# A change to a kernel

A Trainium2 kernel in raw Bass. Each change is traced through the code before it is run; then its result is given, and at the end why.

## The inputs

From the reference program:

~~~python
kernel_name = 'mk_xattn_seq_d2_seqx_r4_2b42ea'
~~~

The reference program's inputs, by name, type and shape:

~~~text
x: float32 [16, 256, 512]
ctx_2048: float32 [16, 256, 512]
mask_BxS2_bf1: bool [16, 256]
L0_xattn_ln1_w: float32 [512]
L0_xattn_ln1_b: float32 [512]
L0_xattn_ln2_w: float32 [512]
L0_xattn_ln2_b: float32 [512]
L0_xattn_maa_x: float32 [512]
L0_xattn_maa_w1: float32 [512, 160]
L0_xattn_maa_w2: float32 [5, 32, 512]
L0_xattn_maa_stack: float32 [5, 512]
L0_xattn_time_decay: float32 [512]
L0_xattn_decay_w1: float32 [512, 64]
L0_xattn_decay_w2: float32 [64, 512]
L0_xattn_faaaa: float32 [32, 16]
L0_xattn_Wr: float32 [512, 512]
L0_xattn_Wk: float32 [512, 512]
L0_xattn_Wv: float32 [512, 512]
L0_xattn_Wg: float32 [512, 512]
L0_xattn_Wo: float32 [512, 512]
L0_xattn_gn_w: float32 [512]
L0_xattn_gn_b: float32 [512]
L0_xattn_ffn_maa_k: float32 [512]
L0_xattn_ffn_maa_r: float32 [512]
L0_xattn_ffn_Wk: float32 [512, 512]
L0_xattn_ffn_Wr: float32 [512, 512]
L0_xattn_ffn_Wv: float32 [512, 512]
L1_xattn_ln1_w: float32 [512]
L1_xattn_ln1_b: float32 [512]
L1_xattn_q_w: float32 [512, 512]
L1_xattn_q_b: float32 [512]
L1_xattn_k_w: float32 [512, 512]
L1_xattn_k_b: float32 [512]
L1_xattn_v_w: float32 [512, 512]
L1_xattn_v_b: float32 [512]
L1_xattn_cproj_w: float32 [512, 512]
L1_xattn_cproj_b: float32 [512]
L1_xattn_ln2_w: float32 [512]
L1_xattn_ln2_b: float32 [512]
L1_xattn_fc_w: float32 [512, 2048]
L1_xattn_fc_b: float32 [2048]
L1_xattn_proj_w: float32 [2048, 512]
L1_xattn_proj_b: float32 [512]
~~~

## The kernel

This version passes the check below. Parts that the changes do not touch are left out, as marked.

~~~python
from contextlib import ExitStack
import concourse.bass as bass
from concourse import mybir
F32 = mybir.dt.float32
F32R = mybir.dt.float32r
U8 = mybir.dt.uint8
ALU = mybir.AluOpType
ACT = mybir.ActivationFunctionType
B, T, E = 16, 256, 512
EC = E // 128
TJ = T // 128
S = 16
MAA, NG, DEC = 32, 5, 64
# ... lines 14 to 19 left out
GK, GW, GV, GR, GG = range(NG)
# ... lines 21 to 29 left out
        self.sem, self.names, self.per = sem, names, len(names)
    def count(self, b, name):
        return b * self.per + self.names.index(name) + 1
def later(b):
    return not isinstance(b, int) or b > 0
def build(nc, x, prev1, prev2, s0, ctxt, mask, vec_a, w_a, maa1, maa2, maa2b, dec1, dec2,
          vec_b, vec_m, w_b, fc_b, rows_b, ident, blocks, sel_in, sel_out, scratch, scratch2, out):
    ctx = ExitStack()
    with ctx:
        def sem(name):
            return ctx.enter_context(nc.semaphore(name))
        def steps(name, names):
            return Steps(sem(name), names)
        def sb(c, name, shape, dt=F32):
            return c.enter_context(nc.sbuf_tensor(name, shape, dt))
        W = sb(ctx, "W", [128, 6, EC, E])
        idn = sb(ctx, "idn", [128, 128])
        small = sb(ctx, "small", [128, 24])
        banks = [ctx.enter_context(nc.psum_tensor(f"bank{i}", [128, 512], F32)) for i in range(8)]
# ... lines 49 to 51 left out
        half_gn = sb(ca, "half_gn", [128, 2, EC])
# ... lines 53 to 65 left out
        rstd = sb(ca, "rstd", [128, TJ])
# ... lines 67 to 71 left out
        x5 = sb(ca, "x5", [128, NG, EC, T])
        xx = x5[:, 0]
        seli32 = x5[:, 0:2].rearrange("p g c (h t) -> p (g c h) t", h=2)
# ... lines 75 to 79 left out
        v_ = sb(ca, "v_", [128, EC, T])
# ... lines 81 to 83 left out
        g2 = sb(ca, "g2", [128, EC, T])
# ... lines 85 to 87 left out
        kv = sb(ca, "kv", [128, 2, 2, T])
        st = sb(ca, "st", [128, 2, 2, T + 1])
        rs = sb(ca, "rs", [128, 2, 2, T])
        att = sb(ca, "att", [128, EC, T])
        sq = sb(ca, "sq", [128, EC, T])
# ... lines 93 to 101 left out
        xk = sb(ca, "xk", [128, EC, T])
        xr = sb(ca, "xr", [128, EC, T])
        kk = sb(ca, "kk", [128, EC, T])
        tr = xk[:, :, :].rearrange("p (j a) t -> p j (a t)", a=2)
        def vcol(name, c):
            return va[:, VA.index(name), c:c + 1]
        WR, WK, WV, WG, WO, FWK, FWR, FWV = range(8)
# ... lines 109 to 115 left out
        halves = ["a", "b"]
        cs = range(EC)
        X_PE = steps("X_PE", ["turn_a", "turn_b", "hid"] + [f"mix{g}{h}" for g in range(NG) for h in halves])
        X_ACT = steps("X_ACT", [f"xn{c}" for c in cs] + ["h1", "h2"])
        X_DVE = steps("X_DVE", ["stat", "mean", "norm", "prev", "shift"] + [f"xx{c}" for c in cs]
                      + [f"mix{g}{c}" for g in range(NG) for c in cs])
        X_POOL = steps("X_POOL", ["eps", "rstd"] + [f"x5{g}{h}" for g in range(NG) for h in halves])
        P_PE = steps("P_PE", ["dh"] + [f"{n}{c}" for c in cs for n in ("zk", "vr")])
        P_ACT = steps("P_ACT", ["dh"] + [f"{n}{c}" for c in cs for n in ("ez", "w", "k", "v", "vhi", "r")])
        P_DVE = steps("P_DVE", [f"vlo{c}" for c in cs])
        G_PE = steps("G_PE", ["ga", "gb"])
        G_ACT = steps("G_ACT", ["tha", "thb"])
        G_DVE = steps("G_DVE", ["ga", "gb"])
        qs = range(S // 2)
        NE = S // 2 + 1
        BONUS = NE - 1
        elements = [(c, e) for c in cs for e in range(NE)]
        def shifted(c, e, by):
            n = c * NE + e + by
            return n // NE, n % NE
        S_PE = steps("S_PE", ["v00", "v01"] + [n for c, e in elements for n in
                                               [f"o{c}{e}"] + (["v%d%d" % shifted(c, e, 2)] if shifted(c, e, 2)[0] < EC else [])])
        S_DVE = steps("S_DVE", [n for c, e in elements for n in
                                [f"kv{c}{e}"] + ([f"scan{c}{e}"] if e < BONUS else []) + ([f"ru{c}"] if e == 1 else [])])
        S_POOL = steps("S_POOL", [n for c in cs for q in qs for n in (f"s0{c}{q}", f"rs{c}{q}")])
# ... lines 141 to 147 stand in the diff
                      + ["th0", "th1"])
        K_DVE = steps("K_DVE", ["x10", "x11", "stat", "mean", "norm", "prev", "shift", "xk", "xr"]
                      + [f"{n}{j}" for j in range(TJ) for n in ("rv", "out")])
        K_POOL = steps("K_POOL", ["eps", "rstd"])
        XB, PB, KB, VBK, AB = banks[0:2], banks[2:4], banks[4], banks[5:7], banks[7]
        def sp_x(sp, b):
            if later(b):
                sp.wait_ge(X_DVE.sem, X_DVE.count(b - 1, "prev"))
            if later(b):
                sp.wait_ge(X_PE.sem, X_PE.count(b - 1, "turn_b"))
            sp.dma_start(x_t[:, :, :], x[b].rearrange("(j p) e -> p j e", p=128)).then_inc(x_in, 16)
            sp.dma_start(pr1[:, :], prev1[b]).then_inc(x_in, 16)
        def sp_s0(sp, b):
            if later(b):
                sp.wait_ge(S_POOL.sem, S_POOL.count(b - 1, f"s0{EC - 1}{S // 2 - 1}"))
            if later(b):
                sp.wait_ge(S_DVE.sem, S_DVE.count(b - 1, f"scan{EC - 1}{S // 2 - 1}"))
            sp.dma_start(s0t[:, :, :], s0[b].rearrange("p (c d) -> p c d", c=EC)).then_inc(s0_in, 16)
        def sp_x1(sp, b):
            if later(b):
                sp.wait_ge(K_DVE.sem, K_DVE.count(b - 1, "out1"))
            sp.dma_start(x1[:, :, :], x[b].rearrange("(j p) e -> p j e", p=128)).then_inc(x1_in, 16)
            sp.dma_start(pr2[:, :], prev2[b]).then_inc(x1_in, 16)
        def sp_save(sp, b):
            sp.wait_ge(K_DVE.sem, K_DVE.count(b, "out1"))
            sp.dma_start(scratch[b].rearrange("(j p) e -> p j e", p=128), tr[:, :, :]).then_inc(saved, 16)
        def x_pe1(pe, b):
            pe.wait_ge(X_DVE.sem, X_DVE.count(b, "norm"))
# ... lines 176 to 187 left out
        def x_pe_hid(pe, b):
            pe.wait_ge(X_DVE.sem, X_DVE.count(b, "xx3"))
            pe.wait_ge(X_ACT.sem, X_ACT.count(b, "xn1"))
            for m, (o, n) in enumerate(((0, 128), (T, MAA))):
                for c in cs:
# ... lines 193 to 206 left out
        def x_act1(act, b):
            if later(b):
                act.wait_ge(X_DVE.sem, X_DVE.count(b - 1, "shift"))
            if later(b):
                act.wait_ge(X_POOL.sem, X_POOL.count(b - 1, f"x5{NG - 1}b"))
            for c in cs:
# ... lines 213 to 221 left out
        def x_dve1(dve, b):
# ... lines 223 to 228 left out
            if later(b):
                dve.wait_ge(X_POOL.sem, X_POOL.count(b - 1, "eps"))
# ... lines 231 to 235 left out
        def x_dve_norm(dve, b):
            dve.wait_ge(X_POOL.sem, X_POOL.count(b, "rstd"))
            dve.wait_ge(X_DVE.sem, X_DVE.count(b, "mean"))
            for j in range(TJ):
                last = dve.tensor_scalar(x_t[:, j, :], x_t[:, j, :], mv[:, j, 0:1], rstd[:, j:j + 1],
                                         ALU.subtract, ALU.mult)
            last.then_inc(X_DVE.sem, 1)
        def x_dve_shift(dve, b):
            if later(b):
                dve.wait_ge(X_POOL.sem, X_POOL.count(b - 1, f"x5{NG - 1}b"))
            dve.tensor_copy(xn[:, :, 0], pr1[:, :]).then_inc(X_DVE.sem, 1)
            dve.wait_ge(X_ACT.sem, X_ACT.count(b, "xn3"))
            dve.wait_ge(X_DVE.sem, X_DVE.count(b, "prev"))
            dve.tensor_tensor(sx[:, :, :], xn[:, :, 0:T], xn[:, :, 1:T + 1], ALU.subtract).then_inc(X_DVE.sem, 1)
        def x_dve_xx(dve, b):
            dve.wait_ge(X_DVE.sem, X_DVE.count(b, "shift"))
            if later(b):
                dve.wait_ge(P_PE.sem, P_PE.count(b - 1, f"zk{EC - 1}"))
            for c in cs:
                dve.scalar_tensor_tensor(xx[:, c, :], sx[:, c, :], vcol("maa_x", c), xn[:, c, 1:T + 1],
                                         ALU.mult, ALU.add).then_inc(X_DVE.sem, 1)
        def x_dve2(dve, b, g):
            if g == 0:
                if later(b):
                    dve.wait_ge(P_PE.sem, P_PE.count(b - 1, f"vr{EC - 1}"))
            if g == GG:
                if later(b):
                    dve.wait_ge(G_PE.sem, G_PE.count(b - 1, "gb"))
            for c in cs:
                if c % 2 == 0:
                    dve.wait_ge(X_PE.sem, X_PE.count(b, f"mix{g}{halves[c // 2]}"))
                dve.scalar_tensor_tensor(x5[:, g, c, :], XB[c // 2][:, (c % 2) * T:(c % 2 + 1) * T],
                                         va[:, VA.index("maa_k") + g, c:c + 1], sx[:, c, :],
                                         ALU.add, ALU.mult).then_inc(X_DVE.sem, 1)
        def x_pool1(pool, b):
            if later(b):
                pool.wait_ge(X_DVE.sem, X_DVE.count(b - 1, "norm"))
            if later(b):
                pool.wait_ge(X_POOL.sem, X_POOL.count(b - 1, "rstd"))
            pool.wait_ge(X_DVE.sem, X_DVE.count(b, "mean"))
            alone(pool, passed)
            pool.tensor_scalar(ve[:, :], mv[:, :, 1], 1.0, EPS, ALU.mult, ALU.add).then_inc(X_POOL.sem, 1)
            pool.wait_ge(X_POOL.sem, X_POOL.count(b, "eps"))
            pool.tensor_tensor(rstd[:, :], ve[:, :], mhalf[:, :], ALU.pow).then_inc(X_POOL.sem, 1)
        def x_pool2(pool, b, g):
            for h in range(2):
                pool.wait_ge(X_DVE.sem, X_DVE.count(b, f"mix{g}{2 * h + 1}"))
                pool.tensor_tensor(x5[:, g, 2 * h:2 * h + 2, :], x5[:, g, 2 * h:2 * h + 2, :],
                                   xn[:, 2 * h:2 * h + 2, 1:T + 1], ALU.add).then_inc(X_POOL.sem, 1)
        def project(pe, bank, half, wt, g, c):
            for i in cs:
                last = pe.matmul(bank[:, half * T:(half + 1) * T], W[:, wt, i, c * 128:(c + 1) * 128],
                                 x5[:, g, i, :], start=(i == 0), stop=(i == EC - 1))
            return last
        def p_pe(pe, b, c):
            if c == 0:
                pe.wait_ge(X_POOL.sem, X_POOL.count(b, f"x5{GW}b"))
                if later(b):
                    pe.wait_ge(G_DVE.sem, G_DVE.count(b - 1, "ga"))
                for i in cs:
                    last = pe.matmul(PB[0][0:DEC, 0:T], d1[:, i, :], x5[:, GW, i, :], start=(i == 0), stop=(i == EC - 1))
                last.then_inc(P_PE.sem, 1)
                pe.wait_ge(P_ACT.sem, P_ACT.count(b, "dh"))
            else:
# ... lines 300 to 314 stand in the diff
                    act.wait_ge(P_PE.sem, P_PE.count(b - 1, f"zk{EC - 1}"))
                act.wait_ge(P_PE.sem, P_PE.count(b, "dh"))
                act.activation(dh[:, :], PB[0][0:DEC, 0:T], ACT.Tanh).then_inc(P_ACT.sem, 1)
            if later(b):
                act.wait_ge(S_DVE.sem, S_DVE.count(b - 1, f"scan{c}{S // 2 - 1}"))
            if c:
                act.wait_ge(P_ACT.sem, P_ACT.count(b, f"w{c - 1}"))
            else:
                if later(b):
                    act.wait_ge(P_ACT.sem, P_ACT.count(b - 1, f"w{EC - 1}"))
            act.wait_ge(P_PE.sem, P_PE.count(b, f"zk{c}"))
            act.activation(ez[:, :], PB[0][:, T:2 * T], ACT.Exp, bias=vcol("time_decay", c)).then_inc(P_ACT.sem, 1)
# ... lines 327 to 334 stand in the diff
            if later(b):
                act.wait_ge(P_DVE.sem, P_DVE.count(b - 1, f"vlo{c}"))
            act.activation(vhi[:, c, :], PB[1][:, 0:T], ACT.Copy).then_inc(P_ACT.sem, 1)
# ... lines 338 to 356 stand in the diff
                if later(b):
                    act.wait_ge(G_DVE.sem, G_DVE.count(b - 1, "gb"))
            act.wait_ge(G_PE.sem, G_PE.count(b, f"g{halves[h]}"))
# ... lines 360 to 368 stand in the diff
               .then_inc(G_DVE.sem, 1)
        def value_bank(c, e):
            return VBK[(c * NE + e) % 2]
        def s_values(pe, b, c, e):
            at = shifted(c, e, -2)
            if at[0] >= 0:
                pe.wait_ge(S_DVE.sem, S_DVE.count(b, "kv%d%d" % at))
            else:
                if later(b):
                    pe.wait_ge(S_DVE.sem, S_DVE.count(b - 1, "kv%d%d" % shifted(EC, e, -2)))
            if e == BONUS:
                pe.wait_ge(S_DVE.sem, S_DVE.count(b, f"ru{c}"))
                last = pe.matmul(value_bank(c, e)[:, 0:T], blk[:, 0, :], ru[:, :], start=True, stop=True)
            else:
# ... lines 383 to 391 left out
        def s_pe(pe, b, c, e):
            if e == 0:
                if c:
                    pe.wait_ge(S_ACT.sem, S_ACT.count(b, f"sq{c - 1}"))
                else:
                    if later(b):
                        pe.wait_ge(S_ACT.sem, S_ACT.count(b - 1, f"sq{EC - 1}"))
            if e == BONUS:
                pe.wait_ge(S_DVE.sem, S_DVE.count(b, f"kv{c}{e}"))
# ... lines 401 to 409 left out
        def s_dve(dve, b, c, e):
            if c == 0 and e == 0:
                dve.wait_ge(P_ACT.sem, P_ACT.count(b, f"r{EC - 1}"))
                dve.wait_ge(s0_in, 16 * b + 16)
                if later(b):
                    dve.wait_ge(S_DVE.sem, S_DVE.count(b - 1, f"kv{EC - 1}{BONUS}"))
            dve.wait_ge(S_PE.sem, S_PE.count(b, f"v{c}{e}"))
            if e == BONUS:
# ... lines 418 to 422 left out
                dve.tensor_tensor(zv[:, :], value_bank(c, e)[:, 0:T], v_[:, c, :], ALU.mult).then_inc(S_DVE.sem, 1)
                return
            if e >= 2:
                dve.wait_ge(S_DVE.sem, S_DVE.count(b, f"scan{c}{e - 2}"))
            elif c:
                dve.wait_ge(S_DVE.sem, S_DVE.count(b, f"scan{c - 1}{BONUS - 2 + e}"))
            dve.tensor_tensor(kv[:, e % 2], value_bank(c, e)[:, :].rearrange("p (e t) -> p e t", e=2),
                              k_[:, c, :].unsqueeze(1).broadcast_to([128, 2, T]), ALU.mult)\
               .then_inc(S_DVE.sem, 1)
            dve.wait_ge(S_DVE.sem, S_DVE.count(b, f"kv{c}{e}"))
            if e >= 2:
                dve.wait_ge(S_POOL.sem, S_POOL.count(b, f"rs{c}{e - 2}"))
            elif c:
                dve.wait_ge(S_POOL.sem, S_POOL.count(b, f"rs{c - 1}{BONUS - 2 + e}"))
            else:
                if later(b):
                    dve.wait_ge(S_POOL.sem, S_POOL.count(b - 1, f"rs{EC - 1}{BONUS - 2 + e}"))
            for n in range(2):
                d = 2 * e + n
                last = dve.tensor_tensor_scan(st[:, e % 2, n, 1:T + 1], w_[:, c, :], kv[:, e % 2, n, :],
                                              s0t[:, c, d:d + 1], ALU.mult, ALU.add)
            last.then_inc(S_DVE.sem, 1)
            if e == 1:
                if c:
                    dve.wait_ge(S_PE.sem, S_PE.count(b, f"v{c - 1}{BONUS}"))
                else:
                    if later(b):
                        dve.wait_ge(S_PE.sem, S_PE.count(b - 1, f"v{EC - 1}{BONUS}"))
                dve.scalar_tensor_tensor(ru[:, :], r_[:, c, :], vcol("bonus", c), k_[:, c, :], ALU.mult, ALU.mult)\
                   .then_inc(S_DVE.sem, 1)
        def s_pool(pool, b, c, q):
            if q == BONUS:
# ... lines 455 to 468 left out
            pool.wait_ge(S_DVE.sem, S_DVE.count(b, f"scan{c}{q}"))
            if q >= 2:
                pool.wait_ge(S_PE.sem, S_PE.count(b, f"o{c}{q - 2}"))
            elif c:
                pool.wait_ge(S_PE.sem, S_PE.count(b, f"o{c - 1}{S // 2 - 2 + q}"))
            else:
                if later(b):
                    pool.wait_ge(S_PE.sem, S_PE.count(b - 1, f"o{EC - 1}{S // 2 - 2 + q}"))
            pool.tensor_tensor(rs[:, q % 2], st[:, q % 2, :, 0:T],
                               r_[:, c, :].unsqueeze(1).broadcast_to([128, 2, T]), ALU.mult)\
                .then_inc(S_POOL.sem, 1)
        def s_act(act, b, c, e):
            if e < BONUS:
                return
            if c == 0:
# ... lines 484 to 496 stand in the diff
            pe.wait_ge(S_ACT.sem, S_ACT.count(b, f"sq{2 * h + 1}"))
            for c in (2 * h, 2 * h + 1):
                last = pe.matmul(KB[:, (c % 2) * T:(c % 2 + 1) * T], blk[:, 2, :], sq[:, c, :],
                                 start=True, stop=True)
            last.then_inc(N_PE.sem, 1)
        def n_act(act, b, h):
# ... lines 503 to 533 stand in the diff
            else:
                pe.wait_ge(K_DVE.sem, K_DVE.count(b, "norm"))
            for c in (2 * h, 2 * h + 1):
                for j in range(TJ):
# ... lines 538 to 573 stand in the diff
                    act.wait_ge(K_DVE.sem, K_DVE.count(b - 1, "xr"))
            act.wait_ge(K_PE.sem, K_PE.count(b, f"turn_{halves[h]}"))
# ... lines 576 to 582 stand in the diff
            kh = kk[:, 2 * h:2 * h + 2, :]
            act.wait_ge(K_PE.sem, K_PE.count(b, f"fk{halves[h]}"))
# ... lines 585 to 594 stand in the diff
            dve.tensor_tensor(x1[:, j, :], x1[:, j, :], KB[:, :], ALU.add).then_inc(K_DVE.sem, 1)
        def k_dve_stat(dve, b):
            dve.wait_ge(K_DVE.sem, K_DVE.count(b, "x11"))
            for j in range(TJ):
                last = dve.bn_stats(stat2[:, j, :], x1[:, j, :])
            last.then_inc(K_DVE.sem, 1)
            dve.wait_ge(K_DVE.sem, K_DVE.count(b, "stat"))
            alone(dve, passed)
            for j in range(TJ):
                last = dve.bn_aggr(mv2[:, j, :], stat2[:, j, :])
            last.then_inc(K_DVE.sem, 1)
        def k_dve_norm(dve, b):
            dve.wait_ge(K_DVE.sem, K_DVE.count(b, "mean"))
            dve.wait_ge(K_POOL.sem, K_POOL.count(b, "rstd"))
            for j in range(TJ):
                last = dve.tensor_scalar(xl[:, j, :], x1[:, j, :], mv2[:, j, 0:1], rstd2[:, j:j + 1],
                                         ALU.subtract, ALU.mult)
            last.then_inc(K_DVE.sem, 1)
        def k_dve2(dve, b):
            dve.tensor_copy(xn2[:, :, 0], pr2[:, :]).then_inc(K_DVE.sem, 1)
            dve.wait_ge(K_DVE.sem, K_DVE.count(b, "prev"))
            dve.wait_ge(K_ACT.sem, K_ACT.count(b, "xn3"))
            dve.tensor_tensor(sx2, xn2[:, :, 0:T], xn2[:, :, 1:T + 1], ALU.subtract).then_inc(K_DVE.sem, 1)
            dve.wait_ge(K_DVE.sem, K_DVE.count(b, "shift"))
            if later(b):
                dve.wait_ge(K_PE.sem, K_PE.count(b - 1, "fr1"))
            if later(b):
                dve.wait_ge(saved, 16 * b)
            for name, dst in (("ffn_maa_k", xk), ("ffn_maa_r", xr)):
                for c in cs:
# ... lines 625 to 631 stand in the diff
               .then_inc(K_DVE.sem, 1)
            dve.wait_ge(K_DVE.sem, K_DVE.count(b, f"rv{j}"))
            dve.scalar_tensor_tensor(tr[:, j, :], tr[:, j, :], 0.5, x1[:, j, :], ALU.mult, ALU.add)\
               .then_inc(K_DVE.sem, 1)
        def k_pool(pool, b):
            if later(b):
                pool.wait_ge(K_DVE.sem, K_DVE.count(b - 1, "norm"))
            pool.wait_ge(K_DVE.sem, K_DVE.count(b, "mean"))
            alone(pool, passed)
            pool.tensor_scalar(ve2[:, :], mv2[:, :, 1], 1.0, EPS, ALU.mult, ALU.add).then_inc(K_POOL.sem, 1)
            pool.wait_ge(K_POOL.sem, K_POOL.count(b, "eps"))
# ... lines 643 to 657 stand in the diff
                if name in p and (not isinstance(b, int) or 0 <= b < B):
                    p[name](eng, b, *more)
            do("s0", 0)
            do("x", 2)
            do("x1", -1)
            for slot in range(-1, len(elements) + lag):
                if 0 <= slot < len(elements):
                    do("S", 0, *elements[slot])
                for name, ahead, *more in SLOTS.get(slot - lag, ()):
                    do(name, ahead, *more)
            for name, ahead, *more in TAIL:
                do(name, ahead, *more)
        def phase_a(eng, p, lag=0):
            def do(name, b, *more):
                if name in p:
                    p[name](eng, b, *more)
            for b in range(2):
                do("x", b)
                for name in ("X_stat", "X_norm", "X_turn", "X_shift"):
                    do(name, b)
# ... lines 678 to 691 stand in the diff
            round_a(eng, p, 0, lag)
            round_a(eng, p, 1, lag)
# ... lines 694 to 704 stand in the diff
        def end_a(eng):
            for s in a_done:
                eng.wait_ge(s.sem, B * s.per)
            eng.wait_ge(saved, 16 * B)
        ca.close()
        cb = ctx.enter_context(ExitStack())
        WQH = sb(cb, "WQH", [128, 4, EC, E], F32R)
        WQL = sb(cb, "WQL", [128, 4, EC, E], F32R)
        vb = sb(cb, "vb", [128, len(VB), EC])
        rows = sb(cb, "rows", [128, 2, E])
        mhalf_b = sb(cb, "mhalf_b", [128, TJ])
        h_in = sb(cb, "h_in", [128, TJ, E])
        cx = sb(cb, "cx", [128, EC, T])
        cxh = sb(cb, "cxh", [128, EC, T], F32R)
# ... lines 719 to 753 left out
        L_ACT = steps("L_ACT", ["cxh"] + [f"{n}{c}" for c in cs for n in ("hn", "hnh")]
                      + ["k0", "k1", "q0", "q1", "k2", "k3", "q2", "q3"])
        L_DVE = steps("L_DVE", ["stat", "mean", "norm", "cxl", "hnl", "mask"])
        V_PE = steps("V_PE", ["v1", "v0"])
        V_DVE = steps("V_DVE", ["v1", "v0"])
        L_POOL = steps("L_POOL", ["eps", "rstd"])
# ... lines 760 to 769 left out
        C_ACT = steps("C_ACT", [f"{n}_{h}" for h in halves for n in ("aot", "aoh")])
# ... lines 771 to 784 left out
        def l_pe(pe, b):
            pe.wait_ge(L_DVE.sem, L_DVE.count(b, "norm"))
# ... lines 787 to 794 left out
        def l_pe_qk(pe, b, slot, c):
# ... lines 796 to 800 left out
            for i in cs:
                wc = slice(c * 128, (c + 1) * 128)
# ... lines 803 to 806 left out
        def l_pe_v(pe, b, j, half):
            if half == 0:
                pe.wait_ge(L_ACT.sem, L_ACT.count(b, f"{'qk'[j]}3"))
            for c in (2 * half, 2 * half + 1):
                tok = slice(j * 128, (j + 1) * 128)
                last = thirds(pe, LB[j][:, :], cxh[:, c, tok], cxl[:, c, tok], WQH[:, 2, c, :], WQL[:, 2, c, :],
                              c == 0, c == EC - 1)
            if half:
# ... lines 815 to 820 left out
        def l_act_turn(act, b):
# ... lines 822 to 825 left out
            for c in cs:
                act.wait_ge(L_PE.sem, L_PE.count(b, f"turn_{halves[c // 2]}"))
# ... lines 828 to 830 left out
        def l_act_qk(act, b, slot, h):
            if later(b):
                act.wait_ge(A_PE.sem, A_PE.count(b - 1, f"s{8 * h + 7}"))
            act.wait_ge(L_PE.sem, L_PE.count(b, f"{'qk'[slot]}_{halves[h]}"))
# ... lines 835 to 851 left out
        def l_dve_norm(dve, b):
            dve.wait_ge(L_DVE.sem, L_DVE.count(b, "mean"))
            dve.wait_ge(L_POOL.sem, L_POOL.count(b, "rstd"))
            for j in range(TJ):
                last = dve.tensor_scalar(h_in[:, j, :], h_in[:, j, :], bmv[:, j, 0:1], brstd[:, j:j + 1],
                                         ALU.subtract, ALU.mult)
# ... lines 858 to 870 left out
        def l_dve_mask(dve, b):
            if later(b):
                dve.wait_ge(A_DVE.sem, A_DVE.count(b - 1, f"m{AH - 1}"))
            dve.tensor_scalar(mneg[:, :], mk8[:, :], 0.0, MASKED, ALU.is_equal, ALU.mult).then_inc(L_DVE.sem, 1)
        def l_dve_v(dve, b, j, half):
            if half == 0:
# ... lines 877 to 881 left out
            dve.tensor_tensor(vt[:, j, :], LB[j][:, :], rows[:, 0, :], ALU.add).then_inc(V_DVE.sem, 1)
        def l_pool(pool, b):
            if later(b):
                pool.wait_ge(L_DVE.sem, L_DVE.count(b - 1, "norm"))
            pool.wait_ge(L_DVE.sem, L_DVE.count(b, "mean"))
            alone(pool, passed)
            pool.tensor_scalar(bve[:, :], bmv[:, :, 1], 1.0, EPS, ALU.mult, ALU.add).then_inc(L_POOL.sem, 1)
# ... lines 889 to 892 left out
        def a_pe(pe, b, h):
# ... lines 894 to 923 left out
            if h >= OUT:
# ... lines 925 to 929 left out
                if n % (AH // 2) == 0:
                    if later(b):
                        pe.wait_ge(C_ACT.sem, C_ACT.count(b - 1, f"aoh_{halves[c // 2]}"))
# ... lines 933 to 936 left out
        def a_dve(dve, b, h):
            if h < AH:
# ... lines 939 to 947 left out
                for j in range(TJ):
                    last = dve.tensor_tensor_reduce(out=sc[:, h % NSC, j, :], in0=SB[h % 2][:, j * T:(j + 1) * T],
                                                    in1=mneg[:, :], scale=1.0, scalar=MASKED, op0=ALU.add, op1=ALU.max,
# ... lines 951 to 955 left out
                dve.tensor_scalar(nmx[:, h % 2, :], mx[:, h % 2, :], -SCALE, None, ALU.mult).then_inc(A_DVE.sem, 1)
            if 1 <= h <= AH:
                n = h - 1
                dve.wait_ge(A_ACT.sem, A_ACT.count(b, f"e{n}"))
                dve.reciprocal(rden[:, n % 2, :], den[:, n % 2, :]).then_inc(A_DVE.sem, 1)
                dve.wait_ge(A_DVE.sem, A_DVE.count(b, f"r{n}"))
                for j in range(TJ):
                    last = dve.tensor_scalar(sc[:, n % NSC, j, :], sc[:, n % NSC, j, :], rden[:, n % 2, j:j + 1], None,
                                             ALU.mult)
# ... lines 965 to 983 left out
        def c_pe_out(pe, b, j, half):
            if half == 0:
# ... lines 986 to 989 left out
            for c in (2 * half, 2 * half + 1):
                tok = slice(j * 128, (j + 1) * 128)
                last = thirds(pe, CB[:, :], aoh[:, c, tok], aol[:, c, tok], WQH[:, 3, c, :], WQL[:, 3, c, :],
                              c == 0, c == EC - 1)
            if half:
                last.then_inc(C_PE.sem, 1)
        def c_dve_low(dve, b, h):
            if later(b):
                dve.wait_ge(C_PE.sem, C_PE.count(b - 1, "c1"))
            dve.wait_ge(C_ACT.sem, C_ACT.count(b, f"aoh_{halves[h]}"))
            half = slice(2 * h, 2 * h + 2)
            dve.tensor_tensor(aol[:, half, :], aot[:, half, :], aoh[:, half, :].bitcast(F32), ALU.subtract)\
               .then_inc(C_DVE.sem, 1)
        def c_dve_hid(dve, b, j, half):
            if half == 0:
# ... lines 1005 to 1008 left out
            dve.tensor_tensor(hb[:, j, :], CB[:, :], hb[:, j, :], ALU.add).then_inc(C_DVE.sem, 1)
# ... lines 1010 to 1017 left out
        def c_pool(pool, b):
            pool.wait_ge(hb_in, 16 * b + 16)
            pool.tensor_tensor(hb[:, :, :], hb[:, :, :], rows[:, 1, :].unsqueeze(1).broadcast_to([128, TJ, E]), ALU.add)\
# ... lines 1021 to 1030 left out
        def round_b(eng, p, i, lag):
            def do(name, ahead, *more):
                b = i + ahead
                if name in p and (not isinstance(b, int) or 0 <= b < B):
                    p[name](eng, b, *more)
            do("hc", 1)
            do("hb", -1)
            for slot in range(AH + OUT + lag):
                if slot < AH + OUT:
                    do("A", 0, slot)
                for name, ahead, *more in B_SLOTS.get(slot - lag, ()):
                    do(name, ahead, *more)
        def phase_b(eng, p, lag=0):
            def do(name, b, *more):
                if name in p:
                    p[name](eng, b, *more)
            for name, *more in (("hc",), ("L_stat",), ("L_norm",), ("L_cx",), ("L_turn",), ("L_low",), ("L_qk", 1, 0), ("L_qk", 1, 1),
                                ("E_qk", 1, 0), ("L_qk", 0, 0), ("L_qk", 0, 1), ("E_qk", 0, 0), ("L_qk", 1, 2),
                                ("L_qk", 1, 3), ("E_qk", 1, 1), ("L_qk", 0, 2), ("L_qk", 0, 3), ("E_qk", 0, 1), ("L_mask",)):
                do(name, 0, *more)
            round_b(eng, p, 0, lag)
            round_b(eng, p, 1, lag)
            with eng.Fori(2, B - 1) as i:
                round_b(eng, p, i, lag)
            round_b(eng, p, B - 1, lag)
            for name, *more in (("hb",), ("C_low", 1), ("C_hb",), ("C_out", 0, 0), ("C_out", 0, 1),
                                ("C_out", 1, 0), ("C_out", 1, 1), ("hid",)):
                do(name, B - 1, *more)
        b_done = [V_PE, V_DVE, L_PE, L_ACT, L_DVE, L_POOL, A_PE, A_ACT, A_DVE, C_PE, C_DVE, C_ACT, C_POOL]
        def end_b(eng):
            for s in b_done:
                eng.wait_ge(s.sem, B * s.per)
            eng.wait_ge(hid_out, 16 * B)
# ... lines 1064 to 1095 left out
        M_ACT = steps("M_ACT", [f"y{c}" for c in cs])
        M_DVE = steps("M_DVE", ["stat", "mean", "norm"])
        M_POOL = steps("M_POOL", ["eps", "rstd"])
# ... lines 1099 to 1127 left out
        def m_pool(pool, b):
            if later(b):
                pool.wait_ge(M_DVE.sem, M_DVE.count(b - 1, "norm"))
            pool.wait_ge(M_DVE.sem, M_DVE.count(b, "mean"))
            alone(pool, passed)
            pool.tensor_scalar(mve[:, :], mmv[:, :, 1], 1.0, EPS, ALU.mult, ALU.add).then_inc(M_POOL.sem, 1)
            pool.wait_ge(M_POOL.sem, M_POOL.count(b, "eps"))
            pool.tensor_tensor(mrstd[:, :], mve[:, :], mhalf_m[:, :], ALU.pow).then_inc(M_POOL.sem, 1)
        def m_dve_norm(dve, b):
            dve.wait_ge(M_DVE.sem, M_DVE.count(b, "mean"))
            dve.wait_ge(M_POOL.sem, M_POOL.count(b, "rstd"))
            for j in range(TJ):
                last = dve.tensor_scalar(hm[:, j, :], hm[:, j, :], mmv[:, j, 0:1], mrstd[:, j:j + 1],
                                         ALU.subtract, ALU.mult)
            last.then_inc(M_DVE.sem, 1)
        def m_pe(pe, b):
            pe.wait_ge(M_DVE.sem, M_DVE.count(b, "norm"))
# ... lines 1145 to 1152 left out
        def m_act(act, b):
            if later(b):
                act.wait_ge(Y_DVE.sem, Y_DVE.count(b - 1, "low"))
            for c in cs:
                act.wait_ge(M_PE.sem, M_PE.count(b, f"turn_{halves[c // 2]}"))
# ... lines 1158 to 1167 left out
        def f_pe(pe, b, c):
# ... lines 1169 to 1175 left out
            q, wc = c // 4, slice((c % 4) * 128, (c % 4 + 1) * 128)
            for i in cs:
# ... lines 1178 to 1200 left out
        def o_pe(pe, b, c):
# ... lines 1202 to 1205 left out
            for j in range(TJ):
                tok = slice(j * 128, (j + 1) * 128)
# ... lines 1208 to 1210 left out
        def o_pool(pool, b):
            pool.wait_ge(hp_in, 16 * b + 16)
            pool.tensor_tensor(hp[:, :, :], hp[:, :, :], pbias[:, :].unsqueeze(1).broadcast_to([128, TJ, E]), ALU.add)\
                .then_inc(O_POOL.sem, 1)
        def o_dve(dve, b):
            dve.wait_ge(O_PE.sem, O_PE.count(b, f"o{FC - 1}"))
            dve.wait_ge(O_POOL.sem, O_POOL.count(b, "hp"))
            for j in range(TJ):
                dve.tensor_tensor(hp[:, j, :], PRB[j][:, :], hp[:, j, :], ALU.add).then_inc(O_DVE.sem, 1)
# ... lines 1220 to 1227 left out
        def round_c(eng, p, i):
            def do(name, ahead, *more):
                b = i + ahead
                if name in p and (not isinstance(b, int) or 0 <= b < B):
                    p[name](eng, b, *more)
            for c in fs:
                do("F", 0, c)
                if c >= OLAG:
                    do("O", 0, c - OLAG)
                for name, ahead in C_SLOTS.get(c, ()):
                    do(name, ahead)
            do("Y", 1)
            for c in range(FC - OLAG, FC):
                do("O", 0, c)
            do("out", 0)
# ... lines 1243 to 1260 left out
        def sp_first_b(sp, b):
            sp.wait_ge(G_PE.sem, G_PE.count(b, "gb"))
# ... lines 1263 to 1265 left out
        def _(sp):
# ... lines 1267 to 1284 left out
            sp.wait_ge(stored, 16 * B)
        @block.scalar
        def _(act):
# ... lines 1288 to 1293 left out
            for n in QKVO:
                act.activation(WQH[:, n], W[:, n], ACT.Copy).then_inc(split_hi, 1)
# ... lines 1296 to 1299 left out
            for n in range(8):
                if n == 6:
                    act.wait_ge(m_in2, 32)
                act.activation(WMH[:, n], W[:, RAW_AT[n]], ACT.Copy).then_inc(msplit_hi, 1)
# ... lines 1304 to 1306 left out
        def _(dve):
# ... lines 1308 to 1320 left out
            for n, w in enumerate(QKVO):
                dve.wait_ge(split_hi, n + 1)
                dve.tensor_tensor(WQL[:, w], W[:, w], WQH[:, w].bitcast(F32), ALU.subtract).then_inc(split_lo, 1)
# ... lines 1324 to 1417 left out
~~~

## The check

Each version is built for the chip and then run in the instruction-level simulator with its race detector on. The run must end, and the outputs must be finite and agree with the reference within bounds. A version can fail by a data race, a semaphore race, a deadlock, NaN or inf, wrong values, a read of memory that it has not written, or a refusal by the build. The simulator fills memory that was never written with NaN and refuses most reads of bytes that still belong to an earlier tile.

## Change 1, to the kernel above

~~~diff
--- before.py
+++ after.py
@@ -141,7 +141,7 @@
         S_ACT = steps("S_ACT", [n for c in cs for n in (f"att{c}", f"sq{c}")])
         N_PE = steps("N_PE", [f"var{h}" for h in halves])
         N_ACT = steps("N_ACT", [f"sd{h}" for h in halves])
-        N_DVE = steps("N_DVE", [f"{n}{h}" for h in halves for n in ("rstd", "norm", "affine", "gate")])
+        N_DVE = steps("N_DVE", [f"{n}{c}" for c in cs for n in ("rstd", "norm", "affine", "gate")])
         K_PE = steps("K_PE", ["wo0", "wo1", "turn_a", "turn_b"] + [f"fk{h}" for h in halves]
                      + ["fr0", "fr1", "fv0", "fv1"])
         K_ACT = steps("K_ACT", [f"xn{c}" for c in cs] + [f"{n}{h}" for h in halves for n in ("relu", "kk")]
@@ -300,15 +300,19 @@
                 pe.wait_ge(P_ACT.sem, P_ACT.count(b, f"k{c - 1}"))
             pe.matmul(PB[0][:, T:2 * T], d2[:, c * 128:(c + 1) * 128], dh[:, :], start=True, stop=True)
             project(pe, PB[0], 0, WK, GK, c).then_inc(P_PE.sem, 1)
-        def p_pe_vr(pe, b, c):
+        def p_pe_vr(pe, b, c, u):
+            if u:
+                if c == 0:
+                    pe.wait_ge(X_POOL.sem, X_POOL.count(b, f"x5{GR}b"))
+                project(pe, PB[1], 1, WR, GR, c).then_inc(P_PE.sem, 1)
+                return
             if c:
                 pe.wait_ge(P_ACT.sem, P_ACT.count(b, f"r{c - 1}"))
             else:
-                pe.wait_ge(X_POOL.sem, X_POOL.count(b, f"x5{GR}b"))
+                pe.wait_ge(X_POOL.sem, X_POOL.count(b, f"x5{GV}b"))
                 if later(b):
                     pe.wait_ge(G_DVE.sem, G_DVE.count(b - 1, "gb"))
             project(pe, PB[1], 0, WV, GV, c)
-            project(pe, PB[1], 1, WR, GR, c).then_inc(P_PE.sem, 1)
         def p_act(act, b, c):
             if c == 0:
                 if later(b):
@@ -327,8 +331,12 @@
             act.wait_ge(P_ACT.sem, P_ACT.count(b, f"ez{c}"))
             act.activation(w_[:, c, :], ez[:, :], ACT.Exp, scale=-1.0).then_inc(P_ACT.sem, 1)
             act.activation(k_[:, c, :], PB[0][:, 0:T], ACT.Copy).then_inc(P_ACT.sem, 1)
-        def p_act_vr(act, b, c):
+        def p_act_vr(act, b, c, u):
+            if u == 0:
+                return
             act.wait_ge(P_PE.sem, P_PE.count(b, f"vr{c}"))
+            if later(b):
+                act.wait_ge(S_DVE.sem, S_DVE.count(b - 1, f"kv{c}{BONUS}"))
             act.activation(v_[:, c, :], PB[1][:, 0:T], ACT.Copy).then_inc(P_ACT.sem, 1)
             if later(b):
                 act.wait_ge(S_PE.sem, S_PE.count(b - 1, f"v{c}{S // 2 - 1}"))
@@ -338,19 +346,25 @@
             if later(b):
                 act.wait_ge(S_POOL.sem, S_POOL.count(b - 1, f"rs{c}{S // 2 - 1}"))
             act.activation(r_[:, c, :], PB[1][:, T:2 * T], ACT.Copy).then_inc(P_ACT.sem, 1)
-        def p_dve(dve, b, c):
+        def p_dve(dve, b, c, u):
+            if u == 0:
+                return
             dve.wait_ge(P_ACT.sem, P_ACT.count(b, f"vhi{c}"))
             if later(b):
                 dve.wait_ge(S_PE.sem, S_PE.count(b - 1, f"v{c}{S // 2 - 1}"))
             dve.tensor_tensor(vlo[:, c, :], v_[:, c, :], vhi[:, c, :].bitcast(F32), ALU.subtract)\
                .then_inc(P_DVE.sem, 1)
-        def g_pe(pe, b, h):
+        def g_pe(pe, b, h, u):
+            if u:
+                project(pe, PB[h], 1, WG, GG, 2 * h + 1).then_inc(G_PE.sem, 1)
+                return
             pe.wait_ge(P_ACT.sem, P_ACT.count(b, f"{'kr'[h]}{EC - 1}"))
             if h == 0:
                 pe.wait_ge(X_POOL.sem, X_POOL.count(b, f"x5{GG}b"))
             project(pe, PB[h], 0, WG, GG, 2 * h)
-            project(pe, PB[h], 1, WG, GG, 2 * h + 1).then_inc(G_PE.sem, 1)
-        def g_act(act, b, h):
+        def g_act(act, b, h, u):
+            if u == 0:
+                return
             if h:
                 act.wait_ge(G_DVE.sem, G_DVE.count(b, "ga"))
             else:
@@ -360,9 +374,8 @@
             act.activation(th[:, :, :], PB[h][:, :].rearrange("p (c t) -> p c t", c=2), ACT.Tanh, scale=0.5)\
                .then_inc(G_ACT.sem, 1)
         def g_dve(dve, b, h):
-            if h == 0:
-                if later(b):
-                    dve.wait_ge(N_DVE.sem, N_DVE.count(b - 1, "gateb"))
+            if later(b):
+                dve.wait_ge(N_DVE.sem, N_DVE.count(b - 1, f"gate{2 * h + 1}"))
             dve.wait_ge(G_ACT.sem, G_ACT.count(b, f"th{halves[h]}"))
             dve.scalar_tensor_tensor(g2[:, 2 * h:2 * h + 2, :], th[:, :, :], 1.0,
                                      PB[h][:, :].rearrange("p (c t) -> p c t", c=2), ALU.add, ALU.mult)\
@@ -484,13 +497,16 @@
                 if later(b):
                     act.wait_ge(K_PE.sem, K_PE.count(b - 1, "wo1"))
                 if later(b):
-                    act.wait_ge(N_DVE.sem, N_DVE.count(b - 1, "normb"))
+                    act.wait_ge(N_DVE.sem, N_DVE.count(b - 1, f"norm{EC - 1}"))
             act.wait_ge(S_PE.sem, S_PE.count(b, f"o{c}{BONUS}"))
             act.activation(att[:, c, :], AB[:, 0:T], ACT.Copy).then_inc(S_ACT.sem, 1)
             act.activation(sq[:, c, :], AB[:, 0:T], ACT.Square).then_inc(S_ACT.sem, 1)
         def n_pe(pe, b, h):
             if later(b):
-                pe.wait_ge(K_DVE.sem, K_DVE.count(b - 1, f"rv{h}"))
+                if h:
+                    pe.wait_ge(K_DVE.sem, K_DVE.count(b - 1, "rv1"))
+                else:
+                    pe.wait_ge(K_ACT.sem, K_ACT.count(b - 1, "th1"))
             else:
                 if h:
                     pe.wait_ge(N_ACT.sem, N_ACT.count(b, "sda"))
@@ -503,31 +519,29 @@
             act.wait_ge(N_PE.sem, N_PE.count(b, f"var{halves[h]}"))
             act.activation(sq[:, 2 * h:2 * h + 2, :], KB[:, :].rearrange("p (c t) -> p c t", c=2), ACT.Sqrt,
                            bias=small[:, 0:1]).then_inc(N_ACT.sem, 1)
-        def n_dve(dve, b, h):
-            x, half = halves[h], slice(2 * h, 2 * h + 2)
-            dve.wait_ge(N_ACT.sem, N_ACT.count(b, f"sd{x}"))
-            dve.reciprocal(sq[:, half, :], sq[:, half, :]).then_inc(N_DVE.sem, 1)
-            dve.wait_ge(N_DVE.sem, N_DVE.count(b, f"rstd{x}"))
-            dve.tensor_tensor(att[:, half, :], att[:, half, :], sq[:, half, :], ALU.mult).then_inc(N_DVE.sem, 1)
-            dve.wait_ge(N_DVE.sem, N_DVE.count(b, f"norm{x}"))
-            for c in (2 * h, 2 * h + 1):
-                last = dve.tensor_scalar(att[:, c, :], att[:, c, :], half_gn[:, 0, c:c + 1], half_gn[:, 1, c:c + 1],
-                                         ALU.mult, ALU.add)
-            last.then_inc(N_DVE.sem, 1)
-            dve.wait_ge(N_DVE.sem, N_DVE.count(b, f"affine{x}"))
-            if h == 0:
-                dve.wait_ge(G_DVE.sem, G_DVE.count(b, "gb"))
-            dve.tensor_tensor(att[:, half, :], att[:, half, :], g2[:, half, :], ALU.mult).then_inc(N_DVE.sem, 1)
-        def k_pe_wo(pe, b, j):
-            if j:
-                pe.wait_ge(K_DVE.sem, K_DVE.count(b, "x10"))
-            else:
-                pe.wait_ge(N_DVE.sem, N_DVE.count(b, "gateb"))
-                pe.wait_ge(N_ACT.sem, N_ACT.count(b, "sdb"))
-            for c in cs:
+        def n_dve(dve, b, c):
+            dve.wait_ge(N_ACT.sem, N_ACT.count(b, f"sd{halves[c // 2]}"))
+            dve.reciprocal(sq[:, c, :], sq[:, c, :]).then_inc(N_DVE.sem, 1)
+            dve.wait_ge(N_DVE.sem, N_DVE.count(b, f"rstd{c}"))
+            dve.tensor_tensor(att[:, c, :], att[:, c, :], sq[:, c, :], ALU.mult).then_inc(N_DVE.sem, 1)
+            dve.wait_ge(N_DVE.sem, N_DVE.count(b, f"norm{c}"))
+            dve.tensor_scalar(att[:, c, :], att[:, c, :], half_gn[:, 0, c:c + 1], half_gn[:, 1, c:c + 1],
+                              ALU.mult, ALU.add).then_inc(N_DVE.sem, 1)
+            dve.wait_ge(N_DVE.sem, N_DVE.count(b, f"affine{c}"))
+            dve.wait_ge(G_DVE.sem, G_DVE.count(b, "gb"))
+            dve.tensor_tensor(att[:, c, :], att[:, c, :], g2[:, c, :], ALU.mult).then_inc(N_DVE.sem, 1)
+        def k_pe_wo(pe, b, j, u):
+            if u == 0:
+                if j:
+                    pe.wait_ge(K_DVE.sem, K_DVE.count(b, "x10"))
+                else:
+                    pe.wait_ge(N_DVE.sem, N_DVE.count(b, f"gate{EC - 1}"))
+                    pe.wait_ge(N_ACT.sem, N_ACT.count(b, "sdb"))
+            for c in (2 * u, 2 * u + 1):
                 last = pe.matmul(KB[:, :], att[:, c, j * 128:(j + 1) * 128], W[:, WO, c, :],
                                  start=(c == 0), stop=(c == EC - 1))
-            last.then_inc(K_PE.sem, 1)
+            if u:
+                last.then_inc(K_PE.sem, 1)
         def k_pe2(pe, b, h):
             if h:
                 pe.wait_ge(K_ACT.sem, K_ACT.count(b, "xn1"))
@@ -538,36 +552,42 @@
                     o = (c % 2) * T + j * 128
                     last = pe.transpose(KB[:, o:o + 128], xl[:, j, c * 128:(c + 1) * 128], idn[:, :])
             last.then_inc(K_PE.sem, 1)
-        def k_pe_fk(pe, b, h):
-            if h:
-                pe.wait_ge(K_ACT.sem, K_ACT.count(b, "relua"))
-            else:
-                pe.wait_ge(K_DVE.sem, K_DVE.count(b, "xk"))
-                pe.wait_ge(K_ACT.sem, K_ACT.count(b, "xn3"))
-            for c in (2 * h, 2 * h + 1):
-                for i in cs:
-                    last = pe.matmul(KB[:, (c % 2) * T:(c % 2 + 1) * T], W[:, FWK, i, c * 128:(c + 1) * 128],
-                                     xk[:, i, :], start=(i == 0), stop=(i == EC - 1))
-            last.then_inc(K_PE.sem, 1)
-        def k_pe_fr(pe, b, j):
-            if j == 0:
-                pe.wait_ge(K_DVE.sem, K_DVE.count(b, "xr"))
-            pe.wait_ge(K_ACT.sem, K_ACT.count(b, "relub" if j == 0 else "th0"))
-            for c in cs:
+        def k_pe_fk(pe, b, h, u):
+            if u == 0:
+                if h:
+                    pe.wait_ge(K_ACT.sem, K_ACT.count(b, "relua"))
+                else:
+                    pe.wait_ge(K_DVE.sem, K_DVE.count(b, "xk"))
+                    pe.wait_ge(K_ACT.sem, K_ACT.count(b, "xn3"))
+            c = 2 * h + u
+            for i in cs:
+                last = pe.matmul(KB[:, u * T:(u + 1) * T], W[:, FWK, i, c * 128:(c + 1) * 128],
+                                 xk[:, i, :], start=(i == 0), stop=(i == EC - 1))
+            if u:
+                last.then_inc(K_PE.sem, 1)
+        def k_pe_fr(pe, b, j, u):
+            if u == 0:
+                if j == 0:
+                    pe.wait_ge(K_DVE.sem, K_DVE.count(b, "xr"))
+                pe.wait_ge(K_ACT.sem, K_ACT.count(b, "relub" if j == 0 else "th0"))
+            for c in (2 * u, 2 * u + 1):
                 last = pe.matmul(KB[:, :], xr[:, c, j * 128:(j + 1) * 128], Wf[:, 0, c, :],
                                  start=(c == 0), stop=(c == EC - 1))
-            last.then_inc(K_PE.sem, 1)
-        def k_pe_fv(pe, b, j):
-            if j == 0:
-                pe.wait_ge(K_ACT.sem, K_ACT.count(b, "th1"))
-            else:
-                pe.wait_ge(K_DVE.sem, K_DVE.count(b, "rv0"))
-                if not isinstance(b, int) or b < B - 1:
-                    pe.wait_ge(N_ACT.sem, N_ACT.count(b + 1, "sda"))
-            for c in cs:
+            if u:
+                last.then_inc(K_PE.sem, 1)
+        def k_pe_fv(pe, b, j, u):
+            if u == 0:
+                if j:
+                    pe.wait_ge(K_DVE.sem, K_DVE.count(b, "rv0"))
+                else:
+                    pe.wait_ge(K_ACT.sem, K_ACT.count(b, "th1"))
+                    if not isinstance(b, int) or b < B - 1:
+                        pe.wait_ge(N_ACT.sem, N_ACT.count(b + 1, "sda"))
+            for c in (2 * u, 2 * u + 1):
                 last = pe.matmul(KB[:, :], kk[:, c, j * 128:(j + 1) * 128], Wf[:, 1, c, :],
                                  start=(c == 0), stop=(c == EC - 1))
-            last.then_inc(K_PE.sem, 1)
+            if u:
+                last.then_inc(K_PE.sem, 1)
         def k_act1(act, b, h):
             if h == 0:
                 if later(b):
@@ -576,7 +596,9 @@
             for c in (2 * h, 2 * h + 1):
                 act.activation(xn2[:, c, 1:T + 1], KB[:, (c % 2) * T:(c % 2 + 1) * T], ACT.Identity,
                                bias=vcol("ln2_b", c), scale=vcol("ln2_w", c)).then_inc(K_ACT.sem, 1)
-        def k_act_fk(act, b, h):
+        def k_act_fk(act, b, h, u):
+            if u == 0:
+                return
             if h == 0:
                 if later(b):
                     act.wait_ge(K_PE.sem, K_PE.count(b - 1, "fv1"))
@@ -585,10 +607,14 @@
             act.activation(kh, KB[:, :].rearrange("p (c t) -> p c t", c=2), ACT.Relu).then_inc(K_ACT.sem, 1)
             act.wait_ge(K_ACT.sem, K_ACT.count(b, f"relu{halves[h]}"))
             act.activation(kh, kh, ACT.Square).then_inc(K_ACT.sem, 1)
-        def k_act_fr(act, b, j):
+        def k_act_fr(act, b, j, u):
+            if u == 0:
+                return
             act.wait_ge(K_PE.sem, K_PE.count(b, f"fr{j}"))
             act.activation(tr[:, j, :], KB[:, :], ACT.Tanh, scale=0.5).then_inc(K_ACT.sem, 1)
-        def k_dve_wo(dve, b, j):
+        def k_dve_wo(dve, b, j, u):
+            if u == 0:
+                return
             if j == 0:
                 dve.wait_ge(x1_in, 32 * b + 32)
             dve.wait_ge(K_PE.sem, K_PE.count(b, f"wo{j}"))
@@ -625,7 +651,9 @@
                     last = dve.scalar_tensor_tensor(dst[:, c, :], sx2[:, c, :], vcol(name, c), xn2[:, c, 1:T + 1],
                                                     ALU.mult, ALU.add)
                 last.then_inc(K_DVE.sem, 1)
-        def k_dve_fv(dve, b, j):
+        def k_dve_fv(dve, b, j, u):
+            if u == 0:
+                return
             dve.wait_ge(K_ACT.sem, K_ACT.count(b, f"th{j}"))
             dve.wait_ge(K_PE.sem, K_PE.count(b, f"fv{j}"))
             dve.scalar_tensor_tensor(tr[:, j, :], tr[:, j, :], 1.0, KB[:, :], ALU.add, ALU.mult)\
@@ -643,15 +671,21 @@
             pool.tensor_tensor(rstd2[:, :], ve2[:, :], mhalf[:, :], ALU.pow).then_inc(K_POOL.sem, 1)
         LAG = 2
         SLOTS = {
-            -1: [("X_mix", 1, 0)], 0: [("wo", -1, 0)], 2: [("X_mix", 1, 1)], 3: [("wo", -1, 1)], 4: [("k_stat", -1)],
-            5: [("X_mix", 1, 2), ("k_norm", -1)], 6: [("P_zk", 1, 0)], 7: [("k_turn", -1, 0)],
-            8: [("X_mix", 1, 3), ("k_turn", -1, 1)], 9: [("k_shift", -1)], 10: [("X_mix", 1, 4)], 11: [("fk", -1, 0)],
-            12: [("P_vr", 1, 0)], 14: [("fk", -1, 1)], 16: [("P_zk", 1, 1)], 18: [("P_vr", 1, 1), ("X_stat", 2)],
-            20: [("fr", -1, 0), ("X_norm", 2)], 22: [("X_turn", 2)], 23: [("fr", -1, 1)], 24: [("X_shift", 2)],
-            25: [("P_zk", 1, 2)], 27: [("P_vr", 1, 2)], 28: [("fv", -1, 0)], 29: [("N", 0, 0)], 31: [("N_out", 0, 0)], 32: [("fv", -1, 1)], 34: [("save", -1)],
+            -1: [("G", 0, 0, 0), ("N_out", -1, 2)], 0: [("G", 0, 0, 1), ("N_out", -1, 3)], 1: [("G", 0, 1, 0)],
+            2: [("G", 0, 1, 1), ("G_out", 0, 0)], 3: [("X_mix", 1, 0), ("G_out", 0, 1)], 4: [("wo", -1, 0, 0)],
+            5: [("wo", -1, 0, 1)], 6: [("wo", -1, 1, 0)], 7: [("wo", -1, 1, 1)], 8: [("X_mix", 1, 1)],
+            9: [("k_stat", -1), ("X_mix", 1, 2)], 10: [("P_zk", 1, 0)], 11: [("X_mix", 1, 3), ("k_norm", -1)],
+            12: [("P_vr", 1, 0, 0)], 13: [("X_mix", 1, 4), ("k_turn", -1, 0)], 14: [("k_turn", -1, 1)],
+            15: [("P_vr", 1, 0, 1), ("k_shift", -1)], 16: [("fk", -1, 0, 0)], 17: [("fk", -1, 0, 1)],
+            18: [("P_zk", 1, 1)], 19: [("fk", -1, 1, 0)], 20: [("fk", -1, 1, 1)], 21: [("P_vr", 1, 1, 0)],
+            22: [("P_vr", 1, 1, 1)], 23: [("fr", -1, 0, 0)], 24: [("fr", -1, 0, 1), ("X_stat", 2)],
+            25: [("fr", -1, 1, 0)], 26: [("fr", -1, 1, 1), ("X_norm", 2)], 27: [("P_zk", 1, 2)], 28: [("N", 0, 0)],
+            29: [("P_vr", 1, 2, 0), ("X_turn", 2)], 30: [("N_out", 0, 0)], 31: [("P_vr", 1, 2, 1), ("X_shift", 2)],
+            32: [("fv", -1, 0, 0)], 33: [("fv", -1, 0, 1), ("N_out", 0, 1)], 34: [("fv", -1, 1, 0)],
+            35: [("fv", -1, 1, 1)],
         }
-        TAIL = [("P_zk", 1, 3), ("X_xx", 2), ("P_vr", 1, 3), ("N", 0, 1), ("X_hid", 2), ("S_begin", 1),
-                ("G", 1, 0), ("G", 1, 1), ("N_out", 0, 1), ("G_out", 1, 0), ("G_out", 1, 1)]
+        TAIL = [("P_zk", 1, 3), ("X_xx", 2), ("P_vr", 1, 3, 0), ("P_vr", 1, 3, 1), ("N", 0, 1), ("S_begin", 1),
+                ("X_hid", 2), ("save", -1)]
         def round_a(eng, p, i, lag):
             def do(name, ahead, *more):
                 b = i + ahead
@@ -678,14 +712,12 @@
                 if b:
                     for c in cs:
                         do("P_zk", 0, c)
-                        do("P_vr", 0, c)
+                        do("P_vr", 0, c, 0)
+                        do("P_vr", 0, c, 1)
                 do("X_xx", b)
                 do("X_hid", b)
                 if b:
                     do("S_begin", 0)
-                    for h in range(2):
-                        do("G", 0, h)
-                        do("G_out", 0, h)
                 else:
                     for g in range(NG):
                         do("X_mix", 0, g)
@@ -694,11 +726,17 @@
             with eng.Fori(2, B - 2) as i:
                 round_a(eng, p, i, lag)
             round_a(eng, p, B - 2, lag)
-            do("first_b", B - 1)
             round_a(eng, p, B - 1, lag)
             do("x1", B - 1)
+            do("first_b", B - 1)
+            do("N_out", B - 1, 2)
+            do("N_out", B - 1, 3)
             for name, *more in (("wo", 0), ("wo", 1), ("k_stat",), ("k_norm",), ("k_turn", 0), ("k_turn", 1), ("k_shift",),
                                 ("fk", 0), ("fk", 1), ("fr", 0), ("fr", 1), ("fv", 0), ("fv", 1), ("save",)):
+                if name in ("wo", "fk", "fr", "fv"):
+                    do(name, B - 1, *more, 0)
+                    do(name, B - 1, *more, 1)
+                    continue
                 do(name, B - 1, *more)
         a_done = [X_PE, X_ACT, X_DVE, X_POOL, P_PE, P_ACT, P_DVE, G_PE, G_ACT, G_DVE, S_PE, S_DVE, S_POOL,
                   S_ACT, N_PE, N_ACT, N_DVE, K_PE, K_ACT, K_DVE, K_POOL]
~~~

### Trace

1. The hunks, in order.
 - `N_DVE` goes from steps per half to steps per chunk c.
 - `p_pe_vr`, `p_act_vr` and `p_dve` gain a unit `u`; the V projection (PB[1] half 0) and the R projection (half 1) split over two slots. A `kv{c}{BONUS}` wait is added before `v_`.
 - `g_pe` and `g_act` split by `u`. `g_dve` waits `gate{2h+1}` for `g2`.
 - `s_act` waits `norm3`. `n_pe` h=0 waits `th1` in place of `rv0`, on KB.
 - `n_dve` works per chunk on `att` and `sq`. `wo`, `fk`, `fr` and `fv` split on KB; the `sda` wait moves to `fv` j=0.
 - SLOTS and TAIL are rewritten; G moves into round b, and N_out 2 and 3 into round b+1.
 - The prologue loses G; the epilogue gains N_out 2 and 3; `first_b` moves later.

2. `N_DVE` counts. The list is rstd0, norm0, affine0, gate0, rstd1 and so on, 16 per batch. DVE issues N_out(0,0) at slot 30, (0,1) at 33, then (-1,2) at -1 and (-1,3) at 0 of the next round, so counts rise in list order. The first trip drops b=-1; the last batch gets 2 and 3 in the epilogue. Total 16·16. Agrees.

3. P_PE and G_PE counts. The V unit does not increment; zk and vr alternate: dh, zk0 (slot 10), vr0 (15), zk1 (18), vr1 (22), zk2 (27), vr2 (31), zk3 and vr3 (TAIL). That is the list order. G increments only at u=1: ga, then gb.

4. Does a split accumulation meet a foreign `start` in its bank? On KB: wo occupies 4-7, turns 13-14, fk 16-20, fr 23-26, N(0,0) 28, fv 32-35, N(0,1) TAIL. No other KB writer lies between a u=0 and its u=1. In PB[1] the V group is complete before R starts; the Trainium skill's PSUM page says `first_mm` clears bits, not data, so V's finished sum stays.

5. Can N(0,0) overwrite KB too early? Its wait `K_ACT.count(b - 1, "th1")` covers the Tanh that last reads KB. fv j=0 then waits `N_ACT.count(b + 1, "sda")`, which covers the Sqrt's read; N(0,1) waits `rv1`. Closed by these three lines.

6. Is `att` or `sq` overwritten while N_out 2 and 3 of b-1 still run? ACT's att0 is behind `wo1` and `norm3`; `wo0` is behind `gate3`, which is after all affine and gate work. Closed. For `g2`, h=0 waits gate1 and h=1 waits gate3 of b-1, the last readers of those halves.

7. Is `x5[GG]` overwritten before the late G reads it? X_mix(1,4) at slot 13 has `G_PE.count(b - 1, "gb")` in `x_dve2`; gb is issued at slot 2. PB[0] and PB[1] wait ga and gb of b-1 before P. Closed. `v_` has its new kv wait, and `xk` as `tr` is guarded by `saved >= 16*b`, with the save in the previous TAIL.

8. Queue order must now be run for cycles. `round_a` emits the S element at slot and the fill of `SLOTS.get(slot - lag)`; `LAG = 2`. The lines that hand lag to each engine are left out. The default 0 fits PE, which produces, and LAG fits its consumers.

9. Early places with DVE at lag 2. PE's wo(-1,1,0) at slot 6 waits x10, issued by DVE at slot 7. DVE's S(7) needs v07, which PE issued at slot 5, and rs05, which needs o03. No cycle. X_mix 2 on PE slot 9 waits DVE slot 10's mix 1; S(10) there needs v11 (PE slot 8) and v08. No cycle. fv j=1 at PE slot 34 waits rv0 at DVE slot 35, whose S(35) needs v38 from PE slot 33. No cycle on the printed waits.

10. fk at slot 16. PE does S(16) = element (1,7), then `pe.wait_ge(K_DVE.sem, K_DVE.count(b, "xk"))`. xk comes from k_shift, slot 15, so DVE slot 17. In that entry `("P_vr", 1, 0, 1)` precedes k_shift, so DVE first does `p_dve`, which waits `vhi0`. With ACT lagged, vhi0 is in ACT slot 17, after S(17). Element 17 is (1,8), BONUS: `act.wait_ge(S_PE.sem, S_PE.count(b, f"o{c}{BONUS}"))` waits o18. PE issues o18 in slot 17, behind the fk wait. PE → DVE → ACT → PE closes.

11. Is it a single accident? fr at slot 25: PE waits `th0`. th0 belongs to fr(-1,0,1), slot 24, so ACT slot 26 if lagged, after S(26) = (2,8), which waits o28. PE issues o28 in slot 26, behind the slot 25 wait. A second cycle, between two queues only. The earlier plan had fr at 20 and 23 with Tanh at ACT slot 22, where S is (2,4) and does nothing: no cycle.

12. Does the cycle vanish without ACT lag? At lag 0 ACT does vhi0 in slot 15 and th0 in slot 24, both before its bonus waits, and neither cycle closes. The earlier spacing (fk 11 then 14, fr 20 then 23, N 29 then fv 32) puts each ACT consumer at lag 2 one slot ahead of the next PE wait, which suits a lagged ACT but does not prove it.

13. Prologue and epilogue. G for batch 0 runs in round 0 after X_mix 0 and P 0; X_mix(1,0) then waits vr3(0). The epilogue runs N_out 2 and 3 before wo, and `first_b` still waits gb. These close.

14. Weighing. Memory ordering and counts hold; the riskiest new access, N(0,0) into KB, is closed by the `th1` wait. What stands is the queue cycle at slots 16 and 25 of rounds with b-1 ≥ 0, certain if ACT carries LAG. The forecast is a deadlock, with the unseen lag argument as the doubt.

Verdict before the run: it deadlocks (chance of passing: 43 in 100).

### Result

The version passed the check.

## Why change 1 passed

A near version failed with a data race:

~~~text
RaceCondition: Single-core race (core 0)
WRITE(v_) without proper synchronization with prior op READ(v_) which is DVE instruction #160, but this WRITE is only synchronized with DVE instructions through #159.
Prior Instruction I-2315 : DVE TensorTensor wait:S[S_PE]>=37 out=[dt.float32@zv_set:[[256, 128], [1, 256]]] in=[dt.float32@bank5_set:[[512, 128], [1, 256]], dt.float32@v__set+512:[[1024, 128], [1, 256]]] op=AluOpType.mult  update:S[S_DVE]++1
Current Instruction I-462 : ACT Activation wait:S[P_PE]>=16 out=[dt.float32@v__set+512:[[1024, 128], [1, 256]]] in=[dt.float32@bank3_set:[[512, 128], [1, 256]], 0, 1, 0] func=ActivationFunctionType.Copy  update:S[P_ACT]++1
~~~

From that version to this one (the hunks that bear on the fault; one other is left out):

~~~diff
--- before.py
+++ after.py
@@ -336,4 +336,6 @@
                 return
             act.wait_ge(P_PE.sem, P_PE.count(b, f"vr{c}"))
+            if later(b):
+                act.wait_ge(S_DVE.sem, S_DVE.count(b - 1, f"kv{c}{BONUS}"))
             act.activation(v_[:, c, :], PB[1][:, 0:T], ACT.Copy).then_inc(P_ACT.sem, 1)
             if later(b):
@@ -674,14 +676,15 @@
             5: [("wo", -1, 0, 1)], 6: [("wo", -1, 1, 0)], 7: [("wo", -1, 1, 1)], 8: [("X_mix", 1, 1)],
             9: [("k_stat", -1), ("X_mix", 1, 2)], 10: [("P_zk", 1, 0)], 11: [("X_mix", 1, 3), ("k_norm", -1)],
-            12: [("P_vr", 1, 0, 0)], 13: [("X_mix", 1, 4), ("k_turn", -1, 0)], 14: [("P_vr", 1, 0, 1), ("k_turn", -1, 1)],
-            15: [("P_zk", 1, 1), ("k_shift", -1)], 16: [("P_vr", 1, 1, 0)], 17: [("P_vr", 1, 1, 1)],
-            18: [("fk", -1, 0, 0)], 19: [("fk", -1, 0, 1)], 20: [("P_zk", 1, 2), ("X_stat", 2)], 21: [("fk", -1, 1, 0)],
-            22: [("fk", -1, 1, 1), ("X_norm", 2)], 23: [("P_vr", 1, 2, 0)], 24: [("P_vr", 1, 2, 1), ("X_turn", 2)],
-            25: [("fr", -1, 0, 0)], 26: [("fr", -1, 0, 1), ("X_shift", 2)], 27: [("P_zk", 1, 3)],
-            28: [("fr", -1, 1, 0)], 29: [("fr", -1, 1, 1)], 30: [("N", 0, 0)], 31: [("P_vr", 1, 3, 0)],
-            32: [("fv", -1, 0, 0), ("N_out", 0, 0)], 33: [("fv", -1, 0, 1)], 34: [("P_vr", 1, 3, 1), ("N_out", 0, 1)],
-            35: [("fv", -1, 1, 0), ("X_xx", 2)],
+            12: [("P_vr", 1, 0, 0)], 13: [("X_mix", 1, 4), ("k_turn", -1, 0)], 14: [("k_turn", -1, 1)],
+            15: [("P_vr", 1, 0, 1), ("k_shift", -1)], 16: [("fk", -1, 0, 0)], 17: [("fk", -1, 0, 1)],
+            18: [("P_zk", 1, 1)], 19: [("fk", -1, 1, 0)], 20: [("fk", -1, 1, 1)], 21: [("P_vr", 1, 1, 0)],
+            22: [("P_vr", 1, 1, 1)], 23: [("fr", -1, 0, 0)], 24: [("fr", -1, 0, 1), ("X_stat", 2)],
+            25: [("fr", -1, 1, 0)], 26: [("fr", -1, 1, 1), ("X_norm", 2)], 27: [("P_zk", 1, 2)], 28: [("N", 0, 0)],
+            29: [("P_vr", 1, 2, 0), ("X_turn", 2)], 30: [("N_out", 0, 0)], 31: [("P_vr", 1, 2, 1), ("X_shift", 2)],
+            32: [("fv", -1, 0, 0)], 33: [("fv", -1, 0, 1), ("N_out", 0, 1)], 34: [("fv", -1, 1, 0)],
+            35: [("fv", -1, 1, 1)],
         }
-        TAIL = [("fv", -1, 1, 1), ("N", 0, 1), ("S_begin", 1), ("X_hid", 2), ("save", -1)]
+        TAIL = [("P_zk", 1, 3), ("X_xx", 2), ("P_vr", 1, 3, 0), ("P_vr", 1, 3, 1), ("N", 0, 1), ("S_begin", 1),
+                ("X_hid", 2), ("save", -1)]
         def round_a(eng, p, i, lag):
             def do(name, ahead, *more):
~~~

The place most easily broken is the reuse of `v_`. `s_dve` reads `v_[:, c, :]` in its bonus multiply, and ACT overwrites the chunk for the next batch.

The message names chunk 2: `v__set+512` is 2·256, and `P_PE>=16` is 9+7, `vr2` of batch 1. The earlier read is `kv28` of batch 0. ACT was synchronized only through DVE instruction #159, likely the last scan behind `scan27`, which the `p_act` wait covers; `kv28` is the next instruction, #160.

In the near version `("P_vr", 1, 2, 1)` stood at 24, before PE reaches element 26, (2,8). In this version at least two things close it. The added `act.wait_ge(S_DVE.sem, S_DVE.count(b - 1, f"kv{c}{BONUS}"))` orders read before write directly. The entry also moved to 31, so PE has passed `pe.wait_ge(S_DVE.sem, S_DVE.count(b, f"kv{c}{e}"))` at 26 before it increments `vr2`. The kernel before the change had that second cover without the added wait, with `P_vr` 2 at 27. That kernel passed, so the added wait was not needed in its schedule; the new schedule was not run with either cover alone.

The rule, from the message, is that one engine's write must be synchronized with another engine's prior read of the same bytes, directly or through a third engine, not only with the instructions before that read. With the entry at 24, `vr2` proved that PE had finished its projection, not that DVE had finished `kv28`.

On a chip. No chip run of this version is shown, and a pass in the simulator leaves that open.

The trace in hindsight. Steps 10 and 11 went wrong, and step 14 rested on them: "certain if ACT carries LAG". Their cycles need PE at lag 0 and ACT at lag 2. Step 8 assumed that ("LAG fits its consumers"), and step 12 said the earlier spacing "suits a lagged ACT".

The passing kernel refutes it. There `("P_zk", 1, 0)` stood at 6, and `p_pe` waits `P_ACT.count(b, "dh")` on PE. A lagged ACT would reach that entry in slot 8, after element 8, (0,8), whose `s_act` waits `o08`. PE issues `o08` in slot 8, behind its wait. The earlier plan would have hung under the same assumption, yet it passed. So ACT does not trail PE by two slots; zero and one are not told apart here.

Step 7 closed `v_` in one clause, without placing `vr2` against `kv28` or noticing the PE wait. The counts in steps 2 and 3 recount correctly.

To carry over. When a schedule change seems to deadlock under an unprinted lag, run the same lag through the passing schedule first. When a projection moves relative to the scan, check that the last read of the buffer it refills is ordered by a wait, direct or through PE.
